# A change to a kernel

A Trainium2 kernel in raw Bass. Each change is traced through the code before it is run; then its result is given, and at the end why.

## The inputs

The reference program's inputs, by name, type and shape:

~~~text
x: float32 [4, 512, 128]
ctx_1024: float32 [4, 32, 128]
L0_attn_Wq: float32 [128, 128]
L0_attn_Wk: float32 [128, 128]
L0_attn_Wv: float32 [128, 128]
L0_attn_Wo: float32 [128, 128]
L0_attn_bo: float32 [128]
L0_xattn_Wq: float32 [128, 1024]
L0_xattn_bq: float32 [1024]
L0_xattn_Wk: float32 [128, 1024]
L0_xattn_bk: float32 [1024]
L0_xattn_Wv: float32 [128, 1024]
L0_xattn_bv: float32 [1024]
L0_xattn_Wo: float32 [1024, 128]
L0_xattn_bo: float32 [128]
L0_ffn_router_w: float32 [128, 8]
L0_ffn_gate_proj: float32 [8, 128, 352]
L0_ffn_up_proj: float32 [8, 128, 352]
L0_ffn_down_proj: float32 [8, 352, 128]
~~~

## The kernel

This version passes the check below. Parts that the changes do not touch are left out, as marked.

~~~python
from contextlib import ExitStack
import concourse.bass as bass
from concourse import mybir
F32 = mybir.dt.float32
BF16 = mybir.dt.bfloat16
F16 = mybir.dt.float16
I32 = mybir.dt.int32
ALU = mybir.AluOpType
ACT = mybir.ActivationFunctionType
AX = mybir.AxisListType
P = 128
B, T, D = 4, 512, 128
NTOK = B * T
NT = NTOK // P
TPB = T // P
H1, DH = 16, 8
H2, DX, M = 16, 64, 32
HM = H2 * M
BM = B * M
NPAIR = H2 // 2
KT4 = HM // P
E, F = 8, 352
NF = -(-F // P)
FP = NF * P
TOPK = 2
NPK = TOPK * NT
NSLOT = TOPK * NTOK // P + E - 1
UNR = 3
NIT = NSLOT // UNR
EPS_Z = 1e-6
EPS_LN = 1e-5
BIG = 1e30
assert NIT * UNR == NSLOT
C_ID = 0
C_TRI = C_ID + P
C_BLK = C_TRI + P
C_SEG = C_BLK + P
C_REV = C_SEG + P
C_IOTA = C_REV + P
C_ONES = C_IOTA + P
C_J128 = C_ONES + P
C_TOK = C_J128 + NSLOT
C_DUMMY = C_TOK + NPK
C_HALF = C_DUMMY + NSLOT
C_EPS = C_HALF + 16
C_NEG = C_EPS + 1
NCONST = C_NEG + 1
VWT_BANK = (1, 2, 4, 5)
VW_BANK = (6, 7, 1, 2)
B_ID, B_STRICT, B_ONE, B_MASK = 0, P, 2 * P, 3 * P
NCONSTB = B_MASK + HM
SEMS = """ld_x0 ld_x1 ld_wqkv ld_wo1 ld_router ld_const ld_tables ld_constb ld_ctx ld_wk ld_wv ld_wq ld_bias ld_wo2 ld_gu ld_dn ld_bo1
 kt_ps vt_ps kt_sb vt_sb g_ps g_sb c_ps c_hi c_r1 c_mid c_r2 c_split csT_ps csT_sb crow_zero crow_ld
 vwt_ps vwt_sb vw_ps vw_sb xb_ready
 qkv_ps er_ready v_ready feat kc_ready kq_ready den_ready z_ready kv_ready u0_ps u1_ps qu_ready intra_ready
 s_ps sblk_ready qt_ps qt_sb inter_ps comb_ready out_ready outT_ps oT_sb wo_ps y1_ready st1_ready var1_ready
 ve1_ready rs1_ready nb1_ready x1_ready x1t_ps x1t_sb sc_ps max_ready sd_ready exp_ready sum_ready rsm_ready pn_ready
 pt_ps pt_sb pv_ps y2_ready st2_ready var2_ready ve2_ready rs2_ready nb2_ready x2_ready x2_ld x2t_ps x2t_sb rt_ps
 logits_ready route e2_ready onehot_ready rank_ps rowsel_ready slot_ps src_ready texp_ready dst_ready gathered xgt_ps xgt_sb
 wb_ready gate_ps up_ps silu_ready a_ready down_ps y_ready z_first z_sum z_st dl_ready z_var z_ve z_rs z_nb zn_ready zn_last out_st""".split()
def decoder_layer(nc, xn, xT, wqkv, wo1, bo1, consts, constb, ctxT, wk, wv, wqT, biases, wo2, router,
                  wgu, wdn, out):
    x2_dram = nc.dram_tensor("x2_rows", (NTOK, D), F32, kind="Internal").ap()
    y_dram = nc.dram_tensor("expert_rows", (TOPK * NTOK + NSLOT * P, D), F32, kind="Internal").ap()
    with ExitStack() as ctx:
        def sb(name, shape, dt=F32):
            return ctx.enter_context(nc.sbuf_tensor(name, shape, dt))
        S = {n: ctx.enter_context(nc.semaphore(n)) for n in SEMS}
        xt_loaded = [ctx.enter_context(nc.semaphore(f"xt_loaded{c}")) for c in range(TPB)]
        x2_stored = [ctx.enter_context(nc.semaphore(f"x2_stored{c}")) for c in range(TPB)]
        y_ld = [ctx.enter_context(nc.semaphore(f"y_ld{g}")) for g in range(4)]
        xg_loaded = [ctx.enter_context(nc.semaphore(f"xg_loaded{c}")) for c in range(UNR)]
        y_scattered = [ctx.enter_context(nc.semaphore(f"y_scattered{c}")) for c in range(UNR)]
        c32 = sb("c32", [P, NCONST])
        cb = sb("cb", [P, NCONSTB], BF16)
        wqkv_sb = sb("wqkv_sb", [P, 3 * D])
        wo1_sb = sb("wo1_sb", [P, D])
        bo1_sb = sb("bo1_sb", [P, D])
        router_sb = sb("router_sb", [P, E])
        wgu_sb = sb("wgu_sb", [P, E * 2 * FP])
        wdn_sb = sb("wdn_sb", [P, E * NF * D])
        ident, tri = c32[:, C_ID:C_ID + P], c32[:, C_TRI:C_TRI + P]
        blockmask, segment = c32[:, C_BLK:C_BLK + P], c32[:, C_SEG:C_SEG + P]
        identb, strictb, onesb = cb[:, B_ID:B_ID + P], cb[:, B_STRICT:B_STRICT + P], cb[:, B_ONE:B_ONE + P]
        causalb = cb[:, B_MASK:B_MASK + HM]
        ctx_sb = sb("ctx_sb", [P, BM])
        early = sb("early", [P, 8 * H2 * DX])
        part = lambda k, n=1: early[:, k * H2 * DX:(k + n) * H2 * DX]
        wk_sb, wv_sb = part(0), part(1)
        wq_sb = part(2).rearrange("p (q d) -> p q d", q=NPAIR)
        wo2_sb = part(3).rearrange("p (q d) -> p q d", q=NPAIR)
        kT = part(4).rearrange("p (q m) -> p q m", q=NPAIR)
        vT = part(5).rearrange("p (q m) -> p q m", q=NPAIR)
        vwT = part(6, 2).rearrange("p (b m) -> p b m", b=B)
        yk = part(0, 4).rearrange("p (k n d) -> p k n d", k=TOPK, d=D)
        z = part(4, 2).rearrange("p (n d) -> p n d", d=D)
        zn = part(6, 2).rearrange("p (n d) -> p n d", d=D)
        bias_sb = sb("bias_sb", [P, 2 * NPAIR + H2 + 1])
        G = sb("G", [P, B, HM])
        VW = sb("VW", [P, B, KT4 * D])
        c_r = sb("c_r", [P, 2, H2])
        c_parts = sb("c_parts", [P, 3, H2], BF16)
        c_partsT = sb("c_partsT", [H2, 3, BM], BF16)
        crow = sb("crow", [P, H2, BM], BF16)
        x_all = sb("x_all", [P, NT, D])
        xb_all = sb("xb_all", [P, NT, D])
        xT_sb = sb("xT_sb", [P, TPB, P])
        ex = sb("ex", [P, 2, 2 * D])
        rl = sb("rl", [P, 2, 2 * D])
        vn = sb("vn", [P, 2, D])
        qk = sb("qk", [P, 2, 2 * D])
        kcum = sb("kcum", [P, D])
        kcq = sb("kcq", [P, D + H1])
        den = sb("den", [P, H1])
        Z = sb("Z", [P, H1])
        kv = sb("kv", [P, 2, DH * D])
        qu = sb("qu", [P, DH * D])
        intra = sb("intra", [P, D])
        osum = sb("osum", [P, D])
        on_t = sb("on_t", [P, D])
        sblk = sb("sblk", [P, D])
        qT = sb("qT", [P, P])
        oT = sb("oT", [P, P])
        y1 = sb("y1", [P, 2, D])
        st = sb("st", [P, 2, 6])
        mv1 = sb("mv1", [P, 2, 2])
        ve = sb("ve", [P, 4])
        negm = sb("negm", [P, 4])
# ... lines 129 to 143 left out
        x2_all = sb("x2_all", [P, NT, D])
# ... lines 145 to 155 left out
        wtop = sb("wtop", [P, TOPK, NT])
# ... lines 157 to 167 left out
        endcmp = sb("endcmp", [P, NSLOT, E])
        texp = sb("texp", [P, NSLOT])
        texpi = sb("texpi", [P, NSLOT], I32)
        rowsel = sb("rowsel", [P, NPK, P], F16)
        tilesel = sb("tilesel", [P, NPK, NSLOT], F16)
        sv = sb("sv", [P, 4, NSLOT])
        src_row = sb("src_row", [P, NSLOT], I32)
        dst_row = sb("dst_row", [P, NSLOT], I32)
        xg = sb("xg", [P, UNR, D])
        xgT = sb("xgT", [P, UNR, P])
        wb = part(4, 4)[:, 0:UNR * 2 * FP].rearrange("p (u f) -> p u f", u=UNR)
        sg = sb("sg", [P, UNR, FP])
        aT = sb("aT", [P, UNR, FP])
        yx = sb("yx", [P, UNR, D])
        stz = sb("stz", [P, NT, 6])
        mvz = sb("mvz", [P, NT, 2])
        vez = sb("vez", [P, NT])
        rsz = sb("rsz", [P, NT])
        negz = sb("negz", [P, NT])
        nbz = sb("nbz", [P, NT])
        ps = [ctx.enter_context(nc.psum_tensor(f"bank{i}", [P, 512], F32)) for i in range(8)]
        block = ctx.enter_context(nc.Block())
        def tile_steps(eng, step, lag):
            for c in range(TPB):
                step(0, c)
            with eng.Fori(1, B) as b:
                for c in range(TPB):
                    step(b, c)
            for c in range(lag):
                step(B, c)
        def on(b, c, lag):
            return not isinstance(b, int) or 0 <= TPB * b + c - lag < NT
        def cnt_of(b, c, lag):
            return TPB * b + (c - lag + 1)
        def carries(b, c, lag):
            k = c - lag
            return 3 * (b + k // TPB) + k % TPB
        def wait(eng, sem, v):
            if not isinstance(v, int) or v > 0:
                eng.wait_ge(sem, v)
        @block.sync
        def _(sp):
            x_rows = xn.rearrange("(n p) d -> p n d", p=P)
            sp.dma_start(xT_sb[:, 0, :], xT[:, 0:P]).then_inc(xt_loaded[0], 16)
            sp.dma_start(wqkv_sb[:], wqkv).then_inc(S["ld_wqkv"], 16)
            sp.dma_start(ctx_sb[:], ctxT).then_inc(S["ld_ctx"], 16)
            sp.dma_start(wk_sb, wk).then_inc(S["ld_wk"], 16)
            sp.dma_start(c32[:, 0:C_REV], consts[:, 0:C_REV]).then_inc(S["ld_const"], 16)
            sp.dma_start(bias_sb[:], biases).then_inc(S["ld_bias"], 16)
            sp.dma_start(wv_sb, wv).then_inc(S["ld_wv"], 16)
            sp.dma_start(wq_sb, wqT).then_inc(S["ld_wq"], 16)
            sp.dma_start(cb[:], constb).then_inc(S["ld_constb"], 16)
            sp.dma_start(wo2_sb, wo2).then_inc(S["ld_wo2"], 16)
            sp.dma_start(xT_sb[:, 1, :], xT[:, P:2 * P]).then_inc(xt_loaded[1], 16)
            sp.dma_start(wo1_sb[:], wo1).then_inc(S["ld_wo1"], 16)
            sp.dma_start(bo1_sb[:], bo1.partition_broadcast(P)).then_inc(S["ld_bo1"], 16)
            sp.dma_start(x_all[:, 0:TPB, :], x_rows[:, 0:TPB, :]).then_inc(S["ld_x0"], 16)
            sp.dma_start(c32[:, C_REV:NCONST], consts[:, C_REV:NCONST]).then_inc(S["ld_tables"], 16)
            for c in range(2, TPB):
                sp.dma_start(xT_sb[:, c, :], xT[:, c * P:(c + 1) * P]).then_inc(xt_loaded[c], 16)
            sp.dma_start(router_sb[:], router).then_inc(S["ld_router"], 16)
            sp.dma_start(x_all[:, TPB:, :], x_rows[:, TPB:, :]).then_inc(S["ld_x1"], 16)
            sp.wait_ge(S["csT_sb"], 1)
            sp.wait_ge(S["crow_zero"], 1)
            for k in range(3):
                sp.dma_start(crow[k:k + 1], c_partsT[:, k, :]).then_inc(S["crow_ld"], 16)
            sp.dma_start(wgu_sb[:], wgu).then_inc(S["ld_gu"], 16)
            sp.dma_start(wdn_sb[:], wdn).then_inc(S["ld_dn"], 16)
            def step(b, c):
                if not isinstance(b, int) or b < B - 1:
                    sp.wait_ge(S["qkv_ps"], cnt_of(b, c, 0))
                    sp.dma_start(xT_sb[:, c, :], xT[:, bass.ds((b + 1) * T + c * P, P)]).then_inc(xt_loaded[c], 16)
                if on(b, c, 4):
                    sp.wait_ge(S["x2_ready"], cnt_of(b, c, 4))
                    sp.dma_start(x2_dram[bass.ds((b - 1) * T + c * P, P), :],
                                 x2_ring[:, c, :]).then_inc(x2_stored[c], 16)
            for c in range(TPB):
                step(0, c)
            with sp.Fori(1, B - 1) as b:
                for c in range(TPB):
                    step(b, c)
            for b in (B - 1, B):
                for c in range(TPB):
                    step(b, c)
            for c in range(TPB):
                sp.wait_ge(x2_stored[c], 16 * (B + 1))
            sp.dma_start(x2_all[:], x2_dram.rearrange("(n p) d -> p n d", p=P)).then_inc(S["x2_ld"], 16)
            for k in range(UNR):
                sp.wait_ge(y_scattered[k], 16 * NIT)
            yv = y_dram[0:TOPK * NTOK, :].rearrange("(k n p) d -> p k n d", p=P, k=TOPK)
            for g in range(4):
                for k in range(TOPK):
                    sp.dma_start(yk[:, k, 4 * g:4 * g + 4, :], yv[:, k, 4 * g:4 * g + 4, :]).then_inc(y_ld[g], 16)
            ov = out.rearrange("(n p) d -> p n d", p=P)
            for g in range(4):
                sp.wait_ge(S["zn_ready"], g + 1)
                if g == 3:
                    sp.wait_ge(S["zn_last"], 1)
                sp.dma_start(ov[:, 4 * g:4 * g + 4, :], zn[:, 4 * g:4 * g + 4, :]).then_inc(S["out_st"], 16)
            sp.wait_ge(S["out_st"], 64)
        @block.tensor
        def _(pe):
            mm = nc.tensor.matmul
            def context_products():
                pe.wait_ge(S["ld_ctx"], 16)
                for w, bank, loaded, done in ((wk_sb, 4, "ld_wk", "kt_ps"), (wv_sb, 6, "ld_wv", "vt_ps")):
                    pe.wait_ge(S[loaded], 16)
                    for q in range(NPAIR):
                        last = mm(ps[bank + q // 4][:, (q % 4) * BM:(q % 4 + 1) * BM], w[:, q * P:(q + 1) * P],
                                  ctx_sb[:], start=True, stop=True)
                    last.then_inc(S[done], 1)
                pe.wait_ge(S["kt_sb"], 1)
                for q in range(NPAIR):
                    last = mm(ps[3][:, 2 * q:2 * q + 2], kT[:, q, :],
                              bias_sb[:, 2 * NPAIR + 2 * q:2 * NPAIR + 2 * q + 2], start=True, stop=True)
                last.then_inc(S["c_ps"], 1)
                def head_products(h, bank, w, t, done):
                    r = slice(DX * (h // NPAIR), DX * (h // NPAIR) + DX)
                    last = mm(ps[bank][:, (h % 4) * BM:(h % 4 + 1) * BM], w[r, h % NPAIR, :], t[r, h % NPAIR, :],
                              start=True, stop=True)
                    if h % 4 == 3:
                        last.then_inc(S[done], 1)
# ... lines 290 to 314 left out
            def step(b, c):
# ... lines 316 to 320 left out
                if on(b, c, 0):
# ... lines 322 to 325 left out
                    pe.wait_ge(xt_loaded[c], 16 * (b + 1))
                    mm(ps[0][:, 0:3 * D], xT_sb[:, c, :], wqkv_sb[:], start=True, stop=True).then_inc(S["qkv_ps"], 1)
                if on(b, c, 2):
                    pe.wait_ge(S["x1_ready"], n(2))
                    wait(pe, S["logits_ready"], n(5))
                    nc.tensor.transpose(ps[4][:, 2 * P:3 * P], x1[:, (c - 2) % TPB, :], ident).then_inc(S["x1t_ps"], 1)
                if on(b, c, 3):
                    pe.wait_ge(S["pn_ready"], n(3))
# ... lines 334 to 351 left out
                if on(b, c, 1):
                    pe.wait_ge(S["out_ready"], n(1))
                    nc.tensor.transpose(ps[7][:, 0:P], on_t[:], ident).then_inc(S["outT_ps"], 1)
                if on(b, c, 3):
                    pe.wait_ge(S["pt_sb"], n(3))
# ... lines 357 to 362 left out
                if on(b, c, 4):
                    pe.wait_ge(S["x2_ready"], n(4))
                    if not on(b, c, 2):
                        wait(pe, S["logits_ready"], n(5))
                    nc.tensor.transpose(ps[4][:, 0:P], x2_ring[:, c, :], ident).then_inc(S["x2t_ps"], 1)
                if on(b, c, 1):
                    pe.wait_ge(S["oT_sb"], n(1))
                    mm(ps[7][:, P:P + D], oT[:], wo1_sb[:], start=True, stop=True).then_inc(S["wo_ps"], 1)
                if on(b, c, 0) and carried:
                    pe.wait_ge(S["feat"], n(0))
                    pe.wait_ge(S["v_ready"], n(0))
                    nc.tensor.transpose(ps[0][:, 0:P], qk[:, c % 2, 0:D], ident).then_inc(S["qt_ps"], 1)
                if on(b, c, 4):
                    pe.wait_ge(S["x2t_sb"], n(4))
                    mm(ps[4][:, P:P + E], x2T[:], router_sb[:], start=True, stop=True).then_inc(S["rt_ps"], 1)
                def running_sum(k):
                    mm(ps[1 + k][:], tri, kv[:, c % 2, k * 512:(k + 1) * 512], start=True,
                       stop=True).then_inc(S[f"u{k}_ps"], 1)
                if first_batch and c == 0:
                    context_products()
# ... lines 383 to 387 left out
                if on(b, c, 0) and carried:
                    pe.wait_ge(S["qt_sb"], carries(b, c, 0))
                    wait(pe, S["y1_ready"], n(1))
                    mm(ps[7][:, 2 * P:2 * P + D], qT[:], sblk[:], start=True, stop=True).then_inc(S["inter_ps"], 1)
                if on(b, c, 0) and c < TPB - 1:
                    if not carried:
                        wait(pe, S["sblk_ready"], carries(b, c, 0))
                    mm(ps[3][:, 0:D], qk[:, c % 2, D:2 * D], vn[:, c % 2, :], start=c == 0, stop=True,
                       skip_group_check=True).then_inc(S["s_ps"], 1)
                if first_batch and c == 3:
                    pe.wait_ge(S["ld_router"], 16)
# ... lines 399 to 401 left out
            mm(ps[0][:, 0:P], strictb, hb, start=True, stop=True)
            mm(ps[0][:, P:2 * P], onesb, hb, start=True, stop=True).then_inc(S["rank_ps"], 1)
            for i in range(NPK):
                if i % 8 == 0:
# ... lines 406 to 411 left out
            def estep(i, u):
                has = lambda lag: not isinstance(i, int) or 0 <= UNR * i + u - lag < NSLOT
                n = lambda lag: UNR * i + (u - lag + 1)
                sl = lambda lag: (u - lag) % UNR
                if has(1):
                    pe.wait_ge(S["wb_ready"], n(1))
                    pe.wait_ge(S["xgt_sb"], n(1))
                    wait(pe, S["silu_ready"], n(2))
                    for k in range(NF):
                        last = mm(ps[0][:, k * P:(k + 1) * P], wb[:, sl(1), k * P:(k + 1) * P], xgT[:, sl(1), :],
                                  start=True, stop=True)
                    last.then_inc(S["gate_ps"], 1)
                if has(0):
                    pe.wait_ge(xg_loaded[u], 16 * (i + 1))
                    wait(pe, S["xgt_sb"], n(1))
                    nc.tensor.transpose(ps[4][:, 0:P], xg[:, u, :], ident).then_inc(S["xgt_ps"], 1)
                if has(1):
                    wait(pe, S["a_ready"], n(2))
                    for k in range(NF):
                        last = mm(ps[1][:, k * P:(k + 1) * P], wb[:, sl(1), FP + k * P:FP + (k + 1) * P],
                                  xgT[:, sl(1), :], start=True, stop=True)
                    last.then_inc(S["up_ps"], 1)
                if has(2):
                    ed = pe.value_load(texpi[0:1, bass.ds(UNR * i + (u - 2), 1)], min_val=0, max_val=E - 1)
                    pe.wait_ge(S["a_ready"], n(2))
                    wait(pe, S["y_ready"], n(3))
                    for k in range(NF):
                        last = mm(ps[3][:, 0:D], aT[:, sl(2), k * P:(k + 1) * P],
                                  wdn_sb[:, bass.ds(ed * (NF * D) + k * D, D)], start=k == 0, stop=k == NF - 1)
                    last.then_inc(S["down_ps"], 1)
            for i in range(2):
                for u in range(UNR):
                    estep(i, u)
            with pe.Fori(2, NIT) as i:
                for u in range(UNR):
                    estep(i, u)
            for u in range(3):
                estep(NIT, u)
        @block.scalar
        def _(ac):
            act_f = nc.scalar.activation
            def context_copies():
                for g in range(4):
                    ac.wait_ge(S["g_ps"], g + 1)
                    act_f(G[:, :, g * P:(g + 1) * P].rearrange("p b (h m) -> p h b m", m=M),
                          ps[4 + g][:].rearrange("p (h b m) -> p h b m", b=B, m=M), ACT.Copy).then_inc(S["g_sb"], 1)
                ac.wait_ge(S["csT_ps"], 1)
                act_f(c_partsT[:].rearrange("p k m -> p (k m)"), ps[3].bitcast(BF16)[0:H2, 0:3 * BM],
                      ACT.Copy).then_inc(S["csT_sb"], 1)
                for b in range(B):
                    ac.wait_ge(S["vw_ps"], b + 1)
                    act_f(VW[:, b, :], ps[VW_BANK[b]][:], ACT.Copy).then_inc(S["vw_sb"], 1)
            def step(b, c):
                n = lambda lag: cnt_of(b, c, lag)
                if on(b, c, 0):
                    s2 = c % 2
                    ac.wait_ge(S["qkv_ps"], n(0))
                    act_f(ex[:, s2, :], ps[0][:, 0:2 * D], ACT.Exp)
                    act_f(rl[:, s2, :], ps[0][:, 0:2 * D], ACT.Relu).then_inc(S["er_ready"], 1)
                if on(b, c, 2):
                    ac.wait_ge(S["x1t_ps"], n(2))
                    act_f(x1T[:], ps[4][:, 2 * P:3 * P], ACT.Copy).then_inc(S["x1t_sb"], 1)
                if on(b, c, 0):
                    act_f(vn[:, c % 2, :], ps[0][:, 2 * D:3 * D], ACT.Copy).then_inc(S["v_ready"], 1)
                if on(b, c, 3):
                    ac.wait_ge(S["pt_ps"], n(3))
                    act_f(pT[:], ps[6][:], ACT.Copy).then_inc(S["pt_sb"], 1)
                if on(b, c, 4):
                    ac.wait_ge(S["nb2_ready"], n(4))
                    ac.wait_ge(x2_stored[c], 16 * b)
                    act_f(x2_ring[:, c, :], y2[:, c % 2, :], ACT.Identity, bias=nb2[:, c % 2:c % 2 + 1],
                          scale=rs2[:, c % 2:c % 2 + 1]).then_inc(S["x2_ready"], 1)
                if on(b, c, 1):
                    ac.wait_ge(S["outT_ps"], n(1))
                    act_f(oT[:], ps[7][:, 0:P], ACT.Copy).then_inc(S["oT_sb"], 1)
                if on(b, c, 4):
                    ac.wait_ge(S["x2t_ps"], n(4))
                    act_f(x2T[:], ps[4][:, 0:P], ACT.Copy).then_inc(S["x2t_sb"], 1)
                if on(b, c, 0) and c > 0:
                    ac.wait_ge(S["qt_ps"], carries(b, c, 0))
                    act_f(qT[:], ps[0][:, 0:P], ACT.Copy).then_inc(S["qt_sb"], 1)
                if on(b, c, 2):
                    ac.wait_ge(S["sd_ready"], n(2))
                    act_f(pr[:, c % 2, :], pr[:, c % 2, :], ACT.Exp, scale=float(DX) ** -0.5).then_inc(S["exp_ready"], 1)
                if on(b, c, 1):
                    s2 = (c - 1) % 2
                    ac.wait_ge(S["nb1_ready"], n(1))
                    act_f(x1[:, (c - 1) % TPB, :], y1[:, s2, :], ACT.Identity, bias=nb1[:, s2:s2 + 1],
                          scale=rs1[:, s2:s2 + 1]).then_inc(S["x1_ready"], 1)
                if isinstance(b, int) and b == 0 and c == 0:
                    context_copies()
            tile_steps(ac, step, 4)
            ac.wait_ge(S["dl_ready"], 1)
            act_f(e2[:], dl[:], ACT.Exp).then_inc(S["e2_ready"], 1)
            ac.preload_act_table_set("silu_and_others")
            ac.wait_ge(S["texp_ready"], 1)
            ac.wait_ge(S["ld_gu"], 16)
            def estep(i, u):
                has = lambda lag: not isinstance(i, int) or 0 <= UNR * i + u - lag < NSLOT
                n = lambda lag: UNR * i + (u - lag + 1)
                if has(0):
                    e = ac.value_load(texpi[0:1, bass.ds(UNR * i + u, 1)], min_val=0, max_val=E - 1)
                    act_f(wb[:, u, :], wgu_sb[:, bass.ds(e * (2 * FP), 2 * FP)], ACT.Copy).then_inc(S["wb_ready"], 1)
                if has(1):
                    ac.wait_ge(S["gate_ps"], n(1))
                    wait(ac, S["a_ready"], n(4))
                    act_f(sg[:, (u - 1) % UNR, :], ps[0][:, 0:FP], ACT.Silu).then_inc(S["silu_ready"], 1)
                if has(0):
                    ac.wait_ge(S["xgt_ps"], n(0))
                    wait(ac, S["up_ps"], UNR * i + u - UNR + 1)
                    act_f(xgT[:, u, :], ps[4][:, 0:P], ACT.Copy).then_inc(S["xgt_sb"], 1)
            for i in range(2):
                for u in range(UNR):
                    estep(i, u)
            with ac.Fori(2, NIT) as i:
                for u in range(UNR):
                    estep(i, u)
            for u in range(3):
                estep(NIT, u)
            for q in range(4):
                ac.wait_ge(S["z_nb"], q + 1)
                for t in range(4 * q, 4 * q + (4 if q < 3 else 2)):
                    last = act_f(zn[:, t, :], z[:, t, :], ACT.Identity, bias=nbz[:, t:t + 1], scale=rsz[:, t:t + 1])
                last.then_inc(S["zn_ready"], 1)
        @block.gpsimd
        def _(pool):
            g = nc.gpsimd
            g.memset(crow[:], 0.0).then_inc(S["crow_zero"], 1)
            def first_residual(k, lo, hi):
                pool.wait_ge(S[f"ld_x{k}"], 16)
                pool.wait_ge(S["ld_bo1"], 16)
                g.tensor_tensor(xb_all[:, lo:hi, :], x_all[:, lo:hi, :], bo1_sb[:].unsqueeze(1).broadcast_to([P, hi - lo, D]),
                                ALU.add).then_inc(S["xb_ready"], 1)
            half = c32[:, C_HALF:C_HALF + 1]
            eps = c32[:, C_EPS:C_EPS + 1]
            neg1 = c32[:, C_NEG:C_NEG + 1]
            def normaliser(k, mv, rs, nb, s2, n):
                pool.wait_ge(S[f"var{k}_ready"], n)
                w = 2 * (k - 1) + s2
                g.tensor_tensor(negm[:, w:w + 1], mv[:, s2, 0:1], neg1, ALU.mult)
                g.tensor_tensor(ve[:, w:w + 1], mv[:, s2, 1:2], eps, ALU.add).then_inc(S[f"ve{k}_ready"], 1)
                pool.wait_ge(S[f"ve{k}_ready"], n)
                g.tensor_tensor(rs[:, s2:s2 + 1], ve[:, w:w + 1], half, ALU.pow).then_inc(S[f"rs{k}_ready"], 1)
                pool.wait_ge(S[f"rs{k}_ready"], n)
                g.tensor_tensor(nb[:, s2:s2 + 1], rs[:, s2:s2 + 1], negm[:, w:w + 1],
                                ALU.mult).then_inc(S[f"nb{k}_ready"], 1)
            def step(b, c):
                n = lambda lag: cnt_of(b, c, lag)
                if on(b, c, 0):
# ... lines 561 to 563 left out
                    g.tensor_tensor(kv[:, s2, :].rearrange("p (d h e) -> p d h e", d=DH, e=DH),
                                    qk[:, s2, D:2 * D].rearrange("p (d h) -> p d h", d=DH).unsqueeze(3)
                                    .broadcast_to([P, DH, H1, DH]),
                                    vn[:, s2, :].rearrange("p (h e) -> p h e", e=DH).unsqueeze(1)
                                    .broadcast_to([P, DH, H1, DH]), ALU.mult).then_inc(S["kv_ready"], 1)
                if isinstance(b, int) and b == 0 and c == 0:
                    first_residual(0, 0, TPB)
# ... lines 571 to 576 left out
                if on(b, c, 2):
                    s2 = (c - 2) % 2
                    pool.wait_ge(S["rsm_ready"], n(2))
                    g.tensor_tensor(pn[:, s2, :].rearrange("p (h m) -> p h m", m=M),
                                    pr[:, s2, :].rearrange("p (h m) -> p h m", m=M),
                                    rsm[:, s2, :].unsqueeze(2).broadcast_to([P, H2, M]), ALU.mult).then_inc(S["pn_ready"], 1)
                if on(b, c, 3):
                    normaliser(2, mv2, rs2, nb2, (c - 3) % 2, n(3))
# ... lines 585 to 588 left out
            for j in range(NSLOT + 6):
                if 0 <= j - 6:
                    t = j - 6
                    if t == 0:
                        pool.wait_ge(S["dst_ready"], 1)
                    pool.wait_ge(S["y_ready"], t + 1)
                    g.indirect_dma_start(y_dram, bass.IndirectOffsetOnAxis(ap=dst_row[:, t:t + 1], axis=0),
                                         yx[:, t % UNR, :], None).then_inc(y_scattered[t % UNR], 16)
                if j < NSLOT:
                    if j >= UNR:
# ... lines 599 to 602 left out
            for q in range(4):
                pool.wait_ge(S["z_var"], q + 1)
                sl = slice(4 * q, 4 * q + 4)
                g.tensor_tensor(vez[:, sl], mvz[:, sl, 1], eps.broadcast_to([P, 4]), ALU.add).then_inc(S["z_ve"], 1)
                pool.wait_ge(S["z_ve"], q + 1)
                g.tensor_tensor(rsz[:, sl], vez[:, sl], c32[:, C_HALF:C_HALF + 4], ALU.pow)
                g.tensor_tensor(negz[:, sl], mvz[:, sl, 0], neg1.broadcast_to([P, 4]), ALU.mult).then_inc(S["z_rs"], 1)
                pool.wait_ge(S["z_rs"], q + 1)
                g.tensor_tensor(nbz[:, sl], rsz[:, sl], negz[:, sl], ALU.mult).then_inc(S["z_nb"], 1)
        @block.vector
        def _(dv):
            v = nc.vector
            TT, TS, STT = v.tensor_tensor, v.tensor_scalar, v.scalar_tensor_tensor
            def context_copies():
# ... lines 617 to 627 left out
                dv.wait_ge(S["c_hi"], 1)
                TT(heads(c_r[:, 0, :]), c_all, heads(c_parts[:, 0, :]), ALU.subtract).then_inc(S["c_r1"], 1)
                dv.wait_ge(S["c_r1"], 1)
                v.tensor_copy(c_parts[:, 1, :], c_r[:, 0, :]).then_inc(S["c_mid"], 1)
                dv.wait_ge(S["c_mid"], 1)
                TT(c_r[:, 1, :], c_r[:, 0, :], c_parts[:, 1, :], ALU.subtract).then_inc(S["c_r2"], 1)
                dv.wait_ge(S["c_r2"], 1)
                v.tensor_copy(c_parts[:, 2, :], c_r[:, 1, :]).then_inc(S["c_split"], 1)
# ... lines 636 to 647 left out
            def step(b, c):
                n = lambda lag: cnt_of(b, c, lag)
                tile = lambda t, lag: t[:, bass.ds(TPB * b + (c - lag), 1), :]
                if on(b, c, 1):
                    dv.wait_ge(S["qu_ready"], n(1))
                    v.tensor_reduce(intra[:], qu[:].rearrange("p (d f) -> p f d", d=DH), AX.X, ALU.add).then_inc(S["intra_ready"], 1)
                if on(b, c, 0):
                    s2 = c % 2
                    dv.wait_ge(S["er_ready"], n(0))
                    STT(qk[:, s2, :], ex[:, s2, :], 1.0, rl[:, s2, :], ALU.min, ALU.add).then_inc(S["feat"], 1)
                if on(b, c, 1) and c > 0:
                    dv.wait_ge(S["s_ps"], carries(b, c, 0))
                    TT(sblk[:], ps[3][:, 0:D], blockmask, ALU.mult).then_inc(S["sblk_ready"], 1)
                if on(b, c, 1) and (c - 1) % TPB:
                    dv.wait_ge(S["intra_ready"], n(1))
# ... lines 663 to 696 left out
                if on(b, c, 1):
                    if isinstance(b, int) and b == 0:
                        dv.wait_ge(S["xb_ready"], min(c, 2))
                    dv.wait_ge(S["wo_ps"], n(1))
                    TT(y1[:, (c - 1) % 2, :].unsqueeze(1), ps[7][:, P:P + D].unsqueeze(1), tile(xb_all, 1),
                       ALU.add).then_inc(S["y1_ready"], 1)
                if on(b, c, 3):
                    dv.wait_ge(S["pv_ps"], n(3))
                    TT(y2[:, (c - 3) % 2, :], ps[6][:, 0:D], x1[:, (c - 3) % TPB, :], ALU.add).then_inc(S["y2_ready"], 1)
                if on(b, c, 1):
                    dv.wait_ge(S["y1_ready"], n(1))
                    v.bn_stats(st[:, 0, :], y1[:, (c - 1) % 2, :]).then_inc(S["st1_ready"], 1)
                if on(b, c, 0):
                    dv.wait_ge(S["den_ready"], n(0))
# ... lines 711 to 713 left out
                if on(b, c, 3):
                    dv.wait_ge(S["y2_ready"], n(3))
                    v.bn_stats(st[:, 1, :], y2[:, (c - 3) % 2, :]).then_inc(S["st2_ready"], 1)
                if on(b, c, 1):
                    v.bn_aggr(mv1[:, (c - 1) % 2, :], st[:, 0, :]).then_inc(S["var1_ready"], 1)
                if on(b, c, 3):
                    dv.wait_ge(S["st2_ready"], n(3))
                if on(b, c, 2):
                    s2 = (c - 2) % 2
                    dv.wait_ge(S["exp_ready"], n(2))
                    v.tensor_reduce(sm[:], pr[:, s2, :].rearrange("p (h m) -> p h m", m=M), AX.X, ALU.add).then_inc(S["sum_ready"], 1)
                if on(b, c, 3):
                    v.bn_aggr(mv2[:, (c - 3) % 2, :], st[:, 1, :]).then_inc(S["var2_ready"], 1)
                if on(b, c, 4):
                    dv.wait_ge(S["rt_ps"], n(4))
                    v.tensor_copy(tile(logits, 4), ps[4][:, P:P + E].unsqueeze(1)).then_inc(S["logits_ready"], 1)
                if on(b, c, 2):
                    dv.wait_ge(S["sum_ready"], n(2))
# ... lines 732 to 734 left out
                def q_times_sum(k):
                    dv.wait_ge(S[f"u{k}_ps"], n(0))
                    return TT(qu[:, 512 * k:512 * k + 512].rearrange("p (a e) -> p a e", e=DH),
                              ps[1 + k][:].rearrange("p (a e) -> p a e", e=DH),
                              qk[:, c % 2, 64 * k:64 * k + 64].unsqueeze(2).broadcast_to([P, 64, DH]), ALU.mult)
# ... lines 740 to 745 left out
            def then(ins):
                count[0] += 1
                ins.then_inc(S["route"], 1)
                dv.wait_ge(S["route"], count[0])
# ... lines 750 to 753 left out
            for k in range(TOPK):
# ... lines 755 to 760 left out
                if k == 0:
                    then(STT(l2nd[:], onehot[:, 0], -3e38, logits[:], ALU.mult, ALU.add))
            TT(hotb[:], onehot[:, 0], onehot[:, 1], ALU.add).then_inc(S["onehot_ready"], 1)
            TT(dl[:], top[:, 1, :], top[:, 0, :], ALU.subtract).then_inc(S["dl_ready"], 1)
            dv.wait_ge(S["rank_ps"], 1)
            totals = ps[0][:, P:2 * P].rearrange("p (n e) -> p e n", e=E)
# ... lines 767 to 790 left out
            for i in range(0, NPK, 8):
                TT(rowsel[:, i:i + 8, :], iota.unsqueeze(1).broadcast_to([P, 8, P]),
                   rowf[:, 0, i:i + 8].unsqueeze(2).broadcast_to([P, 8, P]), ALU.is_equal).then_inc(S["rowsel_ready"], 1)
            dv.wait_ge(S["slot_ps"], 1)
            table = sv[:, 0, :]
            then(v.tensor_copy(table, ps[1][:, 0:NSLOT]))
            then(STT(sv[:, 2, :], table, -1.0, table, ALU.mult, ALU.max))
            TS(src_row[:], sv[:, 2, :], 1.0, -1.0, ALU.max, ALU.add).then_inc(S["src_ready"], 1)
            TS(sv[:, 1, :], sv[:, 2, :], 1.0, -1.0, ALU.max, ALU.add)
            then(TT(endcmp[:], c32[:, C_J128:C_J128 + NSLOT].unsqueeze(2).broadcast_to([P, NSLOT, E]),
                    scan[:, :, NT - 1].unsqueeze(1).broadcast_to([P, NSLOT, E]), ALU.is_ge))
            TS(sv[:, 2, :], table, 0.0, float(NTOK), ALU.is_lt, ALU.mult)
            then(v.tensor_reduce(texp[:], endcmp[:], AX.X, ALU.add))
            TS(texpi[:], texp[:], float(E - 1), None, ALU.min).then_inc(S["texp_ready"], 1)
            STT(sv[:, 3, :], table, 0.0, c32[:, C_DUMMY:C_DUMMY + NSLOT], ALU.is_equal, ALU.mult)
            then(TT(sv[:, 1, :], sv[:, 1, :], sv[:, 2, :], ALU.add))
            TT(dst_row[:], sv[:, 1, :], sv[:, 3, :], ALU.add).then_inc(S["dst_ready"], 1)
            dv.wait_ge(S["e2_ready"], 1)
            then(TS(wtop[:, 1, :], e2[:], 1.0, None, ALU.add))
            then(v.reciprocal(wtop[:, 0, :], wtop[:, 1, :]))
            then(TT(wtop[:, 1, :], wtop[:, 0, :], e2[:], ALU.mult))
            def estep(i, u):
                has = lambda lag: not isinstance(i, int) or 0 <= UNR * i + u - lag < NSLOT
                n = lambda lag: UNR * i + (u - lag + 1)
                sl = (u - 1) % UNR
                if has(3):
                    dv.wait_ge(S["down_ps"], n(3))
                    wait(dv, y_scattered[u], 16 * (i - 1))
                    v.tensor_copy(yx[:, u, :], ps[3][:, 0:D]).then_inc(S["y_ready"], 1)
                if has(1):
                    dv.wait_ge(S["silu_ready"], n(1))
                    dv.wait_ge(S["up_ps"], n(1))
                    wait(dv, S["down_ps"], UNR * i + (u - 1) - UNR + 1)
                    TT(aT[:, sl, :], sg[:, sl, :], ps[1][:, 0:FP], ALU.mult).then_inc(S["a_ready"], 1)
            for i in range(2):
                for u in range(UNR):
                    estep(i, u)
            with dv.Fori(2, NIT) as i:
                for u in range(UNR):
                    estep(i, u)
            for u in range(3):
                estep(NIT, u)
            dv.wait_ge(S["x2_ld"], 16)
            for q in range(4):
                tiles = range(4 * q, 4 * q + 4)
                dv.wait_ge(y_ld[q], 32)
                for t in tiles:
                    last = STT(z[:, t, :], yk[:, 0, t, :], wtop[:, 0, t:t + 1], x2_all[:, t, :], ALU.mult, ALU.add)
                last.then_inc(S["z_first"], 1)
                dv.wait_ge(S["z_first"], q + 1)
                for t in tiles:
                    last = STT(z[:, t, :], yk[:, 1, t, :], wtop[:, 1, t:t + 1], z[:, t, :], ALU.mult, ALU.add)
                last.then_inc(S["z_sum"], 1)
                dv.wait_ge(S["z_sum"], q + 1)
                for t in tiles:
                    last = v.bn_stats(stz[:, t, :], z[:, t, :])
                last.then_inc(S["z_st"], 1)
                dv.wait_ge(S["z_st"], q + 1)
                for t in tiles:
                    last = v.bn_aggr(mvz[:, t, :], stz[:, t, :])
                last.then_inc(S["z_var"], 1)
            dv.wait_ge(S["z_rs"], 4)
            for t in range(NT - 2, NT):
                last = TS(zn[:, t, :], z[:, t, :], mvz[:, t, 0:1], rsz[:, t:t + 1], ALU.subtract, ALU.mult)
            last.then_inc(S["zn_last"], 1)
def layout(inputs):
    import numpy as np
    a = {k: np.asarray(v) for k, v in inputs.items()}
    x = a["x"].reshape(NTOK, D)
    dh = lambda w: w.reshape(D, H1, DH).transpose(0, 2, 1).reshape(D, D)
    wqkv = np.concatenate([dh(a["L0_attn_Wq"]), dh(a["L0_attn_Wk"]), a["L0_attn_Wv"]], axis=1)
    pairs = lambda w: w.reshape(-1, 2, NPAIR, DX).transpose(0, 2, 1, 3).reshape(-1, H2 * DX)
    two = lambda v: pairs(v).reshape(NPAIR, P).T
    bq = np.zeros((2, DX, NPAIR, 2), a["L0_xattn_bq"].dtype)
    for t in range(2):
        bq[t, :, :, t] = two(a["L0_xattn_bq"]).reshape(2, DX, NPAIR)[t]
    biases = np.concatenate([two(a["L0_xattn_bk"]), two(a["L0_xattn_bv"]), bq.reshape(P, H2),
                             a["L0_xattn_bo"].reshape(D, 1)], axis=1)
    dn = a["L0_ffn_down_proj"]
    wdn = np.zeros((E, FP, D), dn.dtype)
    wdn[:, :F] = dn
    wdn = wdn.reshape(E, NF, P, D).transpose(2, 0, 1, 3)
    wgu = np.zeros((D, E, 2, FP), dn.dtype)
    wgu[:, :, 0, :F] = a["L0_ffn_gate_proj"].transpose(1, 0, 2)
    wgu[:, :, 1, :F] = a["L0_ffn_up_proj"].transpose(1, 0, 2)
    i, j = np.arange(P)[:, None], np.arange(P)[None, :]
    c = np.zeros((P, NCONST), np.float32)
    c[:, C_ID:C_ID + P] = i == j
    c[:, C_TRI:C_TRI + P] = i <= j
    c[:, C_BLK:C_BLK + P] = (i % H1) == (j // DH)
    c[:, C_SEG:C_SEG + P] = (j % H1) != 0
    c[:, C_REV:C_REV + P] = E - j % E
    c[:, C_IOTA:C_IOTA + P] = j
    c[:, C_ONES:C_ONES + P] = 1
    c[:, C_J128:C_J128 + NSLOT] = P * np.arange(NSLOT)
    kn = np.arange(NPK)[None, :]
    c[:, C_TOK:C_TOK + NPK] = (P * (kn % NT) + i + 1) * np.where(kn < NT, 1, -1)
    c[:, C_DUMMY:C_DUMMY + NSLOT] = TOPK * NTOK + P * np.arange(NSLOT) + i
    c[:, C_HALF:C_HALF + 16] = -0.5
    c[:, C_EPS] = EPS_LN
    c[:, C_NEG] = -1
    cb = np.zeros((P, NCONSTB), np.float32)
    cb[:, B_ID:B_ID + P] = i == j
    cb[:, B_STRICT:B_STRICT + P] = i < j
    cb[:, B_ONE:B_ONE + P] = 1
    cb[:, B_MASK:B_MASK + HM] = np.where(np.arange(HM)[None, :] % M > i, -BIG, 0)
    return {
        "xn": x, "xT": x.T, "wqkv": wqkv, "wo1": a["L0_attn_Wo"], "bo1": a["L0_attn_bo"].reshape(D),
        "consts": c, "constb": cb.astype(mybir.dt.np(BF16)), "ctxT": a["ctx_1024"].reshape(BM, D).T,
        "wk": pairs(a["L0_xattn_Wk"]), "wv": pairs(a["L0_xattn_Wv"]),
        "wqT": pairs(a["L0_xattn_Wq"]).T.reshape(NPAIR, P, D).transpose(1, 0, 2), "biases": biases,
        "wo2": pairs(a["L0_xattn_Wo"].T).T.reshape(NPAIR, P, D).transpose(1, 0, 2), "router": a["L0_ffn_router_w"],
        "wgu": wgu.reshape(D, E * 2 * FP), "wdn": wdn.reshape(P, E * NF * D),
    }
def kernel(**inputs):
# ... lines 906 to 910 left out
    for name, value in layout(inputs).items():
        value = np.ascontiguousarray(value)
        arrays[f"in_{name}"] = value
        args.append(nc.dram_tensor(f"in_{name}", value.shape, mybir.dt.from_np(value.dtype), kind="ExternalInput").ap())
    out = nc.dram_tensor("out_rows", (NTOK, D), F32, kind="ExternalOutput").ap()
# ... lines 916 to 919 left out
~~~

## The check

Each version is built for the chip and then run in the instruction-level simulator with its race detector on. The run must end, and the outputs must be finite and agree with the reference within bounds. A version can fail by a data race, a semaphore race, a deadlock, NaN or inf, wrong values, a read of memory that it has not written, or a refusal by the build. The simulator fills memory that was never written with NaN and refuses most reads of bytes that still belong to an earlier tile.

## Change 1, to the kernel above

~~~diff
--- before.py
+++ after.py
@@ -45,6 +45,7 @@
 C_EPS = C_HALF + 16
 C_NEG = C_EPS + 1
 NCONST = C_NEG + 1
+Z_BANK = (None, None, 5, 5, 6, 6, 7, 2)
 VWT_BANK = (1, 2, 4, 5)
 VW_BANK = (6, 7, 1, 2)
 B_ID, B_STRICT, B_ONE, B_MASK = 0, P, 2 * P, 3 * P
@@ -57,7 +58,7 @@
  ve1_ready rs1_ready nb1_ready x1_ready x1t_ps x1t_sb sc_ps max_ready sd_ready exp_ready sum_ready rsm_ready pn_ready
  pt_ps pt_sb pv_ps y2_ready st2_ready var2_ready ve2_ready rs2_ready nb2_ready x2_ready x2_ld x2t_ps x2t_sb rt_ps
  logits_ready route e2_ready onehot_ready rank_ps rowsel_ready slot_ps src_ready texp_ready dst_ready gathered xgt_ps xgt_sb
- wb_ready gate_ps up_ps silu_ready a_ready down_ps y_ready z_first z_sum z_st dl_ready z_var z_ve z_rs z_nb zn_ready zn_last out_st""".split()
+ wb_ready gate_ps up_ps silu_ready a_ready down_ps y_ready diag_ready z_first z_sum0 z_sum z_st dl_ready z_var z_ve z_rs z_nb zn_ready zn_last out_st""".split()
 def decoder_layer(nc, xn, xT, wqkv, wo1, bo1, consts, constb, ctxT, wk, wv, wqT, biases, wo2, router,
                   wgu, wdn, out):
     x2_dram = nc.dram_tensor("x2_rows", (NTOK, D), F32, kind="Internal").ap()
@@ -93,7 +94,7 @@
         vT = part(5).rearrange("p (q m) -> p q m", q=NPAIR)
         vwT = part(6, 2).rearrange("p (b m) -> p b m", b=B)
         yk = part(0, 4).rearrange("p (k n d) -> p k n d", k=TOPK, d=D)
-        z = part(4, 2).rearrange("p (n d) -> p n d", d=D)
+        z0 = part(4)[:, 0:4 * D].rearrange("p (n d) -> p n d", d=D)
         zn = part(6, 2).rearrange("p (n d) -> p n d", d=D)
         bias_sb = sb("bias_sb", [P, 2 * NPAIR + H2 + 1])
         G = sb("G", [P, B, HM])
@@ -104,6 +105,7 @@
         crow = sb("crow", [P, H2, BM], BF16)
         x_all = sb("x_all", [P, NT, D])
         xb_all = sb("xb_all", [P, NT, D])
+        diag = (x_all, xb_all)
         xT_sb = sb("xT_sb", [P, TPB, P])
         ex = sb("ex", [P, 2, 2 * D])
         rl = sb("rl", [P, 2, 2 * D])
@@ -186,6 +188,7 @@
         negz = sb("negz", [P, NT])
         nbz = sb("nbz", [P, NT])
         ps = [ctx.enter_context(nc.psum_tensor(f"bank{i}", [P, 512], F32)) for i in range(8)]
+        z_of = lambda t: z0[:, t, :] if t < 4 else ps[Z_BANK[t // 2]][:, t % 4 * D:(t % 4 + 1) * D]
         block = ctx.enter_context(nc.Block())
         def tile_steps(eng, step, lag):
             for c in range(TPB):
@@ -260,9 +263,10 @@
                     sp.dma_start(yk[:, k, 4 * g:4 * g + 4, :], yv[:, k, 4 * g:4 * g + 4, :]).then_inc(y_ld[g], 16)
             ov = out.rearrange("(n p) d -> p n d", p=P)
             for g in range(4):
-                sp.wait_ge(S["zn_ready"], g + 1)
-                if g == 3:
-                    sp.wait_ge(S["zn_last"], 1)
+                if g != 2:
+                    sp.wait_ge(S["zn_ready"], min(g + 1, 3))
+                if g >= 2:
+                    sp.wait_ge(S["zn_last"], g - 1)
                 sp.dma_start(ov[:, 4 * g:4 * g + 4, :], zn[:, 4 * g:4 * g + 4, :]).then_inc(S["out_st"], 16)
             sp.wait_ge(S["out_st"], 64)
         @block.tensor
@@ -447,6 +451,18 @@
                     estep(i, u)
             for u in range(3):
                 estep(NIT, u)
+            pe.wait_ge(S["x2_ld"], 16)
+            for lo, hi in ((4, 8), (8, 12), (12, 14), (14, 16)):
+                mm(ps[Z_BANK[lo // 2]][:, lo % 4 * D:(lo % 4 + hi - lo) * D], ident, x2_all[:, lo:hi, :].rearrange("p n d -> p (n d)"),
+                   start=True, stop=False)
+            for q in range(1, 4):
+                if q == 1:
+                    pe.wait_ge(S["diag_ready"], 4)
+                pe.wait_ge(y_ld[q], 32)
+                for t in range(4 * q, 4 * q + 4):
+                    for k in range(TOPK):
+                        last = mm(z_of(t), diag[k][:, t, :], yk[:, k, t, :], start=False, stop=t in (7, 11, 13, 15) and k == TOPK - 1)
+                last.then_inc(S["z_sum"], 1)
         @block.scalar
         def _(ac):
             act_f = nc.scalar.activation
@@ -528,10 +544,10 @@
                     estep(i, u)
             for u in range(3):
                 estep(NIT, u)
-            for q in range(4):
+            for q in (0, 1, 3):
                 ac.wait_ge(S["z_nb"], q + 1)
                 for t in range(4 * q, 4 * q + (4 if q < 3 else 2)):
-                    last = act_f(zn[:, t, :], z[:, t, :], ACT.Identity, bias=nbz[:, t:t + 1], scale=rsz[:, t:t + 1])
+                    last = act_f(zn[:, t, :], z_of(t), ACT.Identity, bias=nbz[:, t:t + 1], scale=rsz[:, t:t + 1])
                 last.then_inc(S["zn_ready"], 1)
         @block.gpsimd
         def _(pool):
@@ -822,37 +838,48 @@
                     dv.wait_ge(S["up_ps"], n(1))
                     wait(dv, S["down_ps"], UNR * i + (u - 1) - UNR + 1)
                     TT(aT[:, sl, :], sg[:, sl, :], ps[1][:, 0:FP], ALU.mult).then_inc(S["a_ready"], 1)
+            def weight_diagonals(k, half):
+                t = slice(half * (NT // 2), (half + 1) * (NT // 2))
+                shape = [P, NT // 2, P]
+                TT(diag[k][:, t, :], ident.unsqueeze(1).broadcast_to(shape),
+                   wtop[:, k, t].unsqueeze(2).broadcast_to(shape), ALU.mult).then_inc(S["diag_ready"], 1)
             for i in range(2):
                 for u in range(UNR):
                     estep(i, u)
+                    if UNR * i + u < 4:
+                        weight_diagonals((UNR * i + u) // 2, (UNR * i + u) % 2)
             with dv.Fori(2, NIT) as i:
                 for u in range(UNR):
                     estep(i, u)
             for u in range(3):
                 estep(NIT, u)
             dv.wait_ge(S["x2_ld"], 16)
+            dv.wait_ge(y_ld[0], 32)
+            for t in range(4):
+                last = STT(z0[:, t, :], yk[:, 0, t, :], wtop[:, 0, t:t + 1], x2_all[:, t, :], ALU.mult, ALU.add)
+            last.then_inc(S["z_first"], 1)
+            dv.wait_ge(S["z_first"], 1)
+            for t in range(4):
+                last = STT(z0[:, t, :], yk[:, 1, t, :], wtop[:, 1, t:t + 1], z0[:, t, :], ALU.mult, ALU.add)
+            last.then_inc(S["z_sum0"], 1)
             for q in range(4):
                 tiles = range(4 * q, 4 * q + 4)
-                dv.wait_ge(y_ld[q], 32)
+                if q == 0:
+                    dv.wait_ge(S["z_sum0"], 1)
+                else:
+                    dv.wait_ge(S["z_sum"], q)
                 for t in tiles:
-                    last = STT(z[:, t, :], yk[:, 0, t, :], wtop[:, 0, t:t + 1], x2_all[:, t, :], ALU.mult, ALU.add)
-                last.then_inc(S["z_first"], 1)
-                dv.wait_ge(S["z_first"], q + 1)
-                for t in tiles:
-                    last = STT(z[:, t, :], yk[:, 1, t, :], wtop[:, 1, t:t + 1], z[:, t, :], ALU.mult, ALU.add)
-                last.then_inc(S["z_sum"], 1)
-                dv.wait_ge(S["z_sum"], q + 1)
-                for t in tiles:
-                    last = v.bn_stats(stz[:, t, :], z[:, t, :])
+                    last = v.bn_stats(stz[:, t, :], z_of(t))
                 last.then_inc(S["z_st"], 1)
                 dv.wait_ge(S["z_st"], q + 1)
                 for t in tiles:
                     last = v.bn_aggr(mvz[:, t, :], stz[:, t, :])
                 last.then_inc(S["z_var"], 1)
-            dv.wait_ge(S["z_rs"], 4)
-            for t in range(NT - 2, NT):
-                last = TS(zn[:, t, :], z[:, t, :], mvz[:, t, 0:1], rsz[:, t:t + 1], ALU.subtract, ALU.mult)
-            last.then_inc(S["zn_last"], 1)
+            for q in range(2, 4):
+                dv.wait_ge(S["z_rs"], q + 1)
+                for t in range(4 * q + (0 if q == 2 else 2), 4 * q + 4):
+                    last = TS(zn[:, t, :], z_of(t), mvz[:, t, 0:1], rsz[:, t:t + 1], ALU.subtract, ALU.mult)
+                last.then_inc(S["zn_last"], 1)
 def layout(inputs):
     import numpy as np
     a = {k: np.asarray(v) for k, v in inputs.items()}
~~~

### Trace

1. The diff, hunk by hunk.
- `Z_BANK`: tiles 4-7 map to bank 5, 8-11 to bank 6, 12-13 to bank 7, 14-15 to bank 2.
- New semaphores `diag_ready`, `z_sum0`.
- `z` gives way to `z0`, 512 columns at the start of `part(4)`.
- `diag = (x_all, xb_all)`: reuse of two SBUF tensors.
- `z_of(t)`: `z0` for t<4, a PSUM slice otherwise.
- SP: output waits on `zn_ready` and `zn_last` change.
- PE: four seeding matmuls of `x2_all`, then diagonal matmuls onto `yk`, incrementing `z_sum`.
- ACT: normalises groups 0, 1, 3 from `z_of`.
- DVE: `weight_diagonals` in the first four expert steps; group 0 summed into `z0`; `bn_stats` from `z_of`; `TS` for tiles 8-11 and 14-15.

2. PSUM geometry. Seed (4,8): bank 5, columns 0:512. (8,12): bank 6, 0:512. (12,14): `Z_BANK[6]`=7, 0:256. (14,16): `Z_BANK[7]`=2, 256:512. `z_of(5)` is bank 5, 128:256; `z_of(13)` is bank 7, 128:256; `z_of(15)` is bank 2, 384:512. All lie inside seeded columns, and each matmul is at most 512 fp32 wide.

3. Accumulation. One `start=True` per bank, and it writes every column later used. The Trainium skill, "PSUM — Partial Sum Buffer", states that a matmul without the first flag adds where the bit is set, and that any matmul write sets the bit. So the diagonal matmuls add onto x2. No second start falls between. `stop` lands on tiles 7, 11, 13, 15 at k=1, the last write per bank. Value: `diag.T @ yk` scales row p by `wtop[p,k,t]`, so z = x2 + w0·y0 + w1·y1, as before.

4. Are banks 2, 5, 6, 7 free at seeding? The expert loop uses banks 0, 1, 3, 4. The final PE `estep` waits `a_ready` 39, a DVE increment that follows all DVE attention code. ACT's attention reads precede its `wb_ready` increments, for which PE waits. That closes the earlier readers shown. `pe.wait_ge(S["x2_ld"], 16)` covers `x2_all`.

5. Is overwriting `x_all` and `xb_all` safe? Pool reads `x_all` and writes `xb_all` in `first_residual`, incrementing `xb_ready`; DVE waits `min(c, 2)`, reaching 2 at c=2. The call for the second range is in left-out lines. DVE's last read of `xb_all` carries `y1_ready`, and DVE itself waits `y1_ready` n(1) before `bn_stats`, up to 16. The writes therefore come after waits on the same engine. `wtop` is final through `then(TT(wtop[:, 1, :], ...))`, which waits on `route`. The four calls write (k,half) = (0,0),(0,1),(1,0),(1,1): disjoint, whole tensors, `diag_ready` ends at 4, and PE waits for 4. The `y1` add no longer runs by then. Both inputs are SBUF from partition 0.

6. `z0` aliases `wb` slot 0 (704 columns of `part(4)`). `wb` is read by PE gate and up matmuls; the last DVE `estep` with lag 1 waits `up_ps` 39. ACT's writes into `wb` precede through `wb_ready` 39, waited by PE. The old `z` began at the same offset; the closing line is the `up_ps` wait. `z_first` 1 and `z_sum0` 1 order the two sums and `bn_stats` on DVE. `yk` group 0 is covered by `y_ld[0]` 32.

7. `z_sum` counts. PE increments after q=1, 2, 3 giving 1, 2, 3; DVE waits q. The increment sits on the last matmul, and the skill's "TensorE: Matmul & The Clock Gate" states matmuls end in program order. While DVE reads bank 5 (q=1), PE writes banks 6, 7, 2: different banks. While DVE reads bank 6, PE writes 7 and 2. At q=3 PE is finished.

8. Can ACT and DVE meet on one bank? The PSUM page warns that reads against reads collide too. ACT q=1 reads bank 5 after `z_nb` 2, chained through `z_var` 2 and `z_st` 2, so DVE's bank 5 reads are complete. DVE then touches 6, 7, 2 only. ACT q=3 reads tiles 12, 13 in bank 7 after `z_nb` 4, which follows `z_st` 4. DVE's `TS` reads bank 6 (8-11) and bank 2 (14, 15). ACT never reads 6 or 2. ACT's view of PE's writes is carried by `z_sum` → DVE → Pool → `z_nb`. No pair of engines shares a bank unordered.

9. `TS` operands. One PSUM tensor input, two fp32 SBUF pointer scalars, SBUF output: legal. For q=2, `z_rs` 3 is incremented by the `negz` instruction, which follows the `rsz` write on the same partitions of Pool; `rsz` itself carries no increment. Does the increment cover it? Each Q7 core handles its partitions of both instructions in FIFO order, and completion needs all eight cores, so `rsz[:, 8:12]` precedes. `mvz` is covered: `z_rs` 3 follows `z_var` 3, on the last `bn_aggr`. Pool's q=3 work writes columns 12:16 meanwhile, disjoint from 8:12.

10. Output waits. `zn_ready` goes 1 (tiles 0-3), 2 (4-7), 3 (12, 13). `zn_last` goes 1 (8-11), 2 (14, 15). g=0 waits `zn_ready` 1; g=1 waits 2; g=2 waits `zn_last` 1; g=3 waits `zn_ready` 3 and `zn_last` 2. All 16 tiles are written once and covered. Each semaphore has a single incrementing engine.

11. `zn` is `part(6, 2)`, which overlaps the tail of `wb` (2112 columns from offset 4096 reach 6208, past 6144). Writers of `zn` follow `z_nb` or `z_rs`, both after DVE's `up_ps` 39 wait. Closed by that chain.

12. Deadlock? `x2_ld` comes from SP after `x2_stored` reaches 16·5; four stores per c give 64, so the fifth increment must come from left-out lines; that wait is unchanged and is met in the passing code by its completion. `y_ld` needs `y_scattered` 208, from Pool and `y_ready`, not from PE's new tail. `diag_ready` needs only DVE's first four steps. Pool still runs four groups on `z_var` 1-4. No cycle forms. Two semaphores are added, the total near 130; SBUF does not grow.

13. Removed waits: `y_ld[1..3]` on DVE move to PE, the new reader. `z_first` for q≥1 goes with its writes. `z_nb` 3 is no longer waited exactly; ACT waits 4, a monotone count.

14. Weighing. No printed line shows an unordered access, an unmet wait or a changed value. The riskiest new accesses are the PSUM reads by ACT beside DVE, closed by `ac.wait_ge(S["z_nb"], q + 1)` and the bank split, and the overwrite of `xb_all`, closed by DVE's own `y1_ready` wait. Residual doubt lies in the builder's handling of sub-column accumulation groups, which the Trainium skill does not say. The forecast is a pass.

Verdict before the run: it passes the check (chance of passing: 77 in 100).

### Result

The version passed the check.

## Why change 1 passed

A near version failed with a data race:

~~~text
PsumBankConflict: PSUM bank conflict (core 0): Activation READ(bank6) and the earlier DVE READ(bank6) both use PSUM bank 6, partitions 0-31, and nothing orders them: the earlier instruction is DVE instruction #530 and engine Activation is only synchronized with DVE instructions through #520.
[cut]
~~~

From that version to this one (the hunks that bear on the fault; 3 others are left out):

~~~diff
--- before.py
+++ after.py
@@ -46,5 +46,5 @@
 C_NEG = C_EPS + 1
 NCONST = C_NEG + 1
-Z_BANK = (None, 5, 6, 7)
+Z_BANK = (None, None, 5, 5, 6, 6, 7, 2)
 VWT_BANK = (1, 2, 4, 5)
 VW_BANK = (6, 7, 1, 2)
@@ -189,5 +189,5 @@
         nbz = sb("nbz", [P, NT])
         ps = [ctx.enter_context(nc.psum_tensor(f"bank{i}", [P, 512], F32)) for i in range(8)]
-        z_of = lambda t: z0[:, t, :] if t < 4 else ps[Z_BANK[t // 4]][:, t % 4 * D:(t % 4 + 1) * D]
+        z_of = lambda t: z0[:, t, :] if t < 4 else ps[Z_BANK[t // 2]][:, t % 4 * D:(t % 4 + 1) * D]
         block = ctx.enter_context(nc.Block())
         def tile_steps(eng, step, lag):
@@ -544,7 +545,7 @@
             for u in range(3):
                 estep(NIT, u)
-            for q in range(4):
+            for q in (0, 1, 3):
                 ac.wait_ge(S["z_nb"], q + 1)
-                for t in range(4 * q, 4 * q + (4 if q < 2 else 2)):
+                for t in range(4 * q, 4 * q + (4 if q < 3 else 2)):
                     last = act_f(zn[:, t, :], z_of(t), ACT.Identity, bias=nbz[:, t:t + 1], scale=rsz[:, t:t + 1])
                 last.then_inc(S["zn_ready"], 1)
@@ -877,5 +878,5 @@
             for q in range(2, 4):
                 dv.wait_ge(S["z_rs"], q + 1)
-                for t in range(4 * q + 2, 4 * q + 4):
+                for t in range(4 * q + (0 if q == 2 else 2), 4 * q + 4):
                     last = TS(zn[:, t, :], z_of(t), mvz[:, t, 0:1], rsz[:, t:t + 1], ALU.subtract, ALU.mult)
                 last.then_inc(S["zn_last"], 1)
~~~

The risk lies in the final normalisation, where ACT and DVE both read z from PSUM. The rule comes from the Trainium skill, "PSUM — Partial Sum Buffer": two engines on one bank and quadrant at once collide, reads against reads included, even on disjoint columns. The message enforces the same rule.

In the near version bank 6 held tiles 8-11. ACT read tiles 8 and 9 after `z_nb` 3. DVE's `TS` read tiles 10 and 11 after `z_rs` 3. Both waits are met by Pool, and neither engine waits for the other. After `z_var` 3 the `TS` instructions are DVE's only reads of bank 6, so that is the pair "Activation READ(bank6)" and "DVE instruction #530". ACT's chain through `z_nb` reached only "#520".

In this version `for q in (0, 1, 3)` keeps ACT off bank 6, and `(0 if q == 2 else 2)` gives DVE all four tiles there. Group 3 had the same split on bank 7 (the printed message does not name it). `Z_BANK[t // 2]` now puts tiles 12-13 in bank 7 for ACT and 14-15 in bank 2 for DVE.

In the final phase DVE reads ACT's banks 5 and 7 only in `bn_stats`, after its `z_sum` wait on PE's writes. `ac.wait_ge(S["z_nb"], q + 1)` follows those reads through `z_st` and `z_var`. The pass is a simulator result; the chip is not run.

The trace in hindsight. Step 8 decided it.

False steps:
- Step 6, "704 columns": a slot is `2 * FP` = 768.
- Step 11, "2112 columns ... reach 6208": 2304 columns reach 6400. The overlap and its closing chain stand.
- Step 8, "ACT never reads 6 or 2": true only of the final loop. ACT earlier reads `ps[6][:]` into `pT` and `VW_BANK` banks 6 and 2.
- Step 12, "near 130": 124 + 18 = 142.

Steps 4, 5 and 12 rested on left-out lines: earlier bank readers, the second `first_residual` call, the fifth `x2_stored` increment. The result settles these, and step 14's doubt about sub-column groups, for build and simulator.

To carry over. When a change moves a tensor from SBUF into PSUM and ACT and DVE split its tiles, map each tile to its bank and check that no bank is read by both engines without a wait chain between the reads; disjoint columns do not separate them.
